# Last-key value projection packed into one PSUM bank, and the first MLP row transposes moved earlier at the end of the self-attention phase

A Trainium2 kernel in raw Bass, reviewed for correctness before it was run.

## The reference

~~~python
import numpy as np
import jax
import jax.numpy as jnp
def _softmax(x, axis=-1):
    return jax.nn.softmax(x, axis=axis)
def _gelu(x):
    return jax.nn.gelu(x, approximate=True)
def _silu(x):
    return jax.nn.silu(x)
def _sigmoid(x):
    return jax.nn.sigmoid(x)
def _layernorm(x, axis=-1, eps=1e-05):
    m = jnp.mean(x, axis=axis, keepdims=True)
    v = jnp.var(x, axis=axis, keepdims=True)
    return (x - m) / jnp.sqrt(v + eps)
def _scatter_add(tgt, idx, src, axis=0):
    return tgt.at[idx].add(src)
def _segment_sum(src, seg, n):
    return jax.ops.segment_sum(src, seg, n)
kernel_name = 'mk_perceiver_d1_seqx_r2_850773'
def setup_inputs(seed: int=0):
    np.random.seed(seed)
    _w = jnp.asarray
    def _rec_inputs():
        import jax
        import jax.numpy as jnp
        _rk = jax.random.key(seed)
        x = -0.0002928 + 1 * jax.random.normal(jax.random.fold_in(_rk, 1), (64, 32, 512), jnp.float32)
        _lenS = 32 - jax.random.randint(jax.random.fold_in(_rk, 7), (64,), 0, max(1, 32 // 4) + 1, jnp.int32)
        _lenS2 = 257 - jax.random.randint(jax.random.fold_in(_rk, 8), (64,), 0, max(1, 257 // 4) + 1, jnp.int32)
        _ctx_1024P = jax.random.normal(jax.random.fold_in(_rk, 11), (64, 16, 512), jnp.float32)
        _ctx_1024c = jax.random.dirichlet(jax.random.fold_in(_rk, 511), 0.3 * jnp.ones((16,), jnp.float32), (64, 257))
        _ctx_1024t = jnp.einsum('bsk,bkd->bsd', _ctx_1024c, _ctx_1024P)
        _ctx_1024t = _ctx_1024t * jax.lax.rsqrt(jnp.mean(jnp.square(_ctx_1024t)) + 1e-12) * 0.953939
        ctx_1024 = 4.13588e-05 + 0.999923 * (_ctx_1024t + 0.3 * jax.random.normal(jax.random.fold_in(_rk, 611), (64, 257, 512), jnp.float32))
        return (x, ctx_1024)
    x, ctx_1024 = _rec_inputs()
    def _L0_xattn_setup():
        import jax, jax.numpy as jnp
        import numpy as np
        DIM = 512
        NUM_HEADS = 16
        DIM_HEAD = 64
        INNER = NUM_HEADS * DIM_HEAD
        SCALE = DIM_HEAD ** (-0.5)
        def _layernorm(x, gamma, beta, eps=1e-05):
            mu = jnp.mean(x, axis=-1, keepdims=True)
            var = jnp.mean(jnp.square(x - mu), axis=-1, keepdims=True)
            return (x - mu) * jax.lax.rsqrt(var + eps) * gamma + beta
        key = jax.random.key(seed)
        ks = jax.random.split(key, 8)
        B, SQ, SK = (2, 1024, 2048)
        x = jax.random.normal(ks[0], (B, SQ, DIM), dtype=jnp.float32)
        context = jax.random.normal(ks[1], (B, SK, DIM), dtype=jnp.float32)
        ln_gamma = jnp.ones((DIM,), jnp.float32)
        ln_beta = jnp.zeros((DIM,), jnp.float32)
        w_q = jax.random.normal(ks[2], (DIM, INNER), dtype=jnp.float32) / np.sqrt(DIM)
        w_kv = jax.random.normal(ks[3], (DIM, 2 * INNER), dtype=jnp.float32) / np.sqrt(DIM)
        w_out = jax.random.normal(ks[4], (INNER, DIM), dtype=jnp.float32) / np.sqrt(INNER)
        b_out = jnp.zeros((DIM,), jnp.float32)
        gate = jnp.array([0.5], jnp.float32)
        return {'x': x, 'context': context, 'ln_gamma': ln_gamma, 'ln_beta': ln_beta, 'w_q': w_q, 'w_kv': w_kv, 'w_out': w_out, 'b_out': b_out, 'gate': gate}
    _L0_xattn_all = _L0_xattn_setup()
    _L0_xattn_in = {k: v for k, v in _L0_xattn_all.items() if k in ('ln_gamma', 'ln_beta', 'w_q', 'w_kv', 'w_out', 'b_out', 'gate')}
    del _L0_xattn_all
    def _L0_attn_setup():
        import jax, jax.numpy as jnp
        import numpy as np
        DIMS = 512
        HEADS = 16
        HEAD_DIM = DIMS // HEADS
        key = jax.random.key(seed)
        k_x, k_q, k_k, k_v = jax.random.split(key, 4)
        scale = 1.0 / np.sqrt(DIMS)
        return {'input_seq_embs': jax.random.normal(k_x, (4, 2048, DIMS), dtype=jnp.float32), 'W_Q': jax.random.normal(k_q, (DIMS, DIMS), dtype=jnp.float32) * scale, 'W_K': jax.random.normal(k_k, (DIMS, DIMS), dtype=jnp.float32) * scale, 'W_V': jax.random.normal(k_v, (DIMS, DIMS), dtype=jnp.float32) * scale}
    _L0_attn_all = _L0_attn_setup()
    _L0_attn_in = {k: v for k, v in _L0_attn_all.items() if k in ('W_Q', 'W_K', 'W_V')}
    del _L0_attn_all
    def _L0_ffn_setup():
        import jax, jax.numpy as jnp
        import numpy as np
        DIM = 512
        HIDDEN = 1536
        SCALE = 1.0 / 127.0
        def _dequant(w_int, dtype):
            return w_int.astype(dtype) * jnp.asarray(SCALE, dtype)
        key = jax.random.key(seed)
        k_x, k_g, k_u, k_d = jax.random.split(key, 4)
        x = jax.random.normal(k_x, (4, 1024, DIM), dtype=jnp.float32)
        w_gate = jax.random.randint(k_g, (HIDDEN, DIM), -127, 128, dtype=jnp.int32)
        w_up = jax.random.randint(k_u, (HIDDEN, DIM), -127, 128, dtype=jnp.int32)
        w_down = jax.random.randint(k_d, (DIM, HIDDEN), -127, 128, dtype=jnp.int32)
        return {'x': x, 'w_gate': w_gate, 'w_up': w_up, 'w_down': w_down}
    _L0_ffn_all = _L0_ffn_setup()
    _L0_ffn_in = {k: v for k, v in _L0_ffn_all.items() if k in ('w_gate', 'w_up', 'w_down')}
    del _L0_ffn_all
    return {'x': x, 'ctx_1024': ctx_1024, 'L0_xattn_ln_gamma': _L0_xattn_in['ln_gamma'], 'L0_xattn_ln_beta': _L0_xattn_in['ln_beta'], 'L0_xattn_w_q': _L0_xattn_in['w_q'], 'L0_xattn_w_kv': _L0_xattn_in['w_kv'], 'L0_xattn_w_out': _L0_xattn_in['w_out'], 'L0_xattn_b_out': _L0_xattn_in['b_out'], 'L0_xattn_gate': _L0_xattn_in['gate'], 'L0_attn_W_Q': _L0_attn_in['W_Q'], 'L0_attn_W_K': _L0_attn_in['W_K'], 'L0_attn_W_V': _L0_attn_in['W_V'], 'L0_ffn_w_gate': _L0_ffn_in['w_gate'], 'L0_ffn_w_up': _L0_ffn_in['w_up'], 'L0_ffn_w_down': _L0_ffn_in['w_down']}
def reference(x, ctx_1024, L0_xattn_ln_gamma, L0_xattn_ln_beta, L0_xattn_w_q, L0_xattn_w_kv, L0_xattn_w_out, L0_xattn_b_out, L0_xattn_gate, L0_attn_W_Q, L0_attn_W_K, L0_attn_W_V, L0_ffn_w_gate, L0_ffn_w_up, L0_ffn_w_down):
    import jax
    import jax.numpy as jnp
    def _L0_xattn_ref(x, context, ln_gamma, ln_beta, w_q, w_kv, w_out, b_out, gate):
        import jax, jax.numpy as jnp
        import numpy as np
        DIM = 512
        NUM_HEADS = 16
        DIM_HEAD = 64
        INNER = NUM_HEADS * DIM_HEAD
        SCALE = DIM_HEAD ** (-0.5)
        def _layernorm(x, gamma, beta, eps=1e-05):
            mu = jnp.mean(x, axis=-1, keepdims=True)
            var = jnp.mean(jnp.square(x - mu), axis=-1, keepdims=True)
            return (x - mu) * jax.lax.rsqrt(var + eps) * gamma + beta
        B, SQ, _ = x.shape
        SK = context.shape[1]
        xn = _layernorm(x, ln_gamma, ln_beta)
        q = (xn @ w_q).reshape(B, SQ, NUM_HEADS, DIM_HEAD)
        kv = context @ w_kv
        k, v = jnp.split(kv, 2, axis=-1)
        k = k.reshape(B, SK, NUM_HEADS, DIM_HEAD)
        v = v.reshape(B, SK, NUM_HEADS, DIM_HEAD)
        scores = jnp.einsum('bqhd,bkhd->bhqk', q * SCALE, k)
        attn = jax.nn.softmax(scores, axis=-1)
        out = jnp.einsum('bhqk,bkhd->bqhd', attn, v).reshape(B, SQ, INNER)
        out = out @ w_out + b_out
        return out * jnp.tanh(gate[0])
    def _L0_attn_ref(input_seq_embs, W_Q, W_K, W_V):
        import jax, jax.numpy as jnp
        import numpy as np
        DIMS = 512
        HEADS = 16
        HEAD_DIM = DIMS // HEADS
        B, L, d = input_seq_embs.shape
        H, hd = (HEADS, HEAD_DIM)
        Q = (input_seq_embs @ W_Q.T).reshape(B, L, H, hd)
        K = (input_seq_embs @ W_K.T).reshape(B, L, H, hd)
        V = (input_seq_embs @ W_V.T).reshape(B, L, H, hd)
        sK = jax.nn.softmax(jnp.swapaxes(K, -1, -2), axis=-1)
        tran_V = jnp.einsum('bldh,blhe->blde', sK, V)
        out = jnp.einsum('blhd,blde->blhe', jax.nn.softmax(Q, axis=-1), tran_V)
        return out.reshape(B, L, d)
    def _L0_ffn_ref(x, w_gate, w_up, w_down):
        import jax, jax.numpy as jnp
        import numpy as np
        DIM = 512
        HIDDEN = 1536
        SCALE = 1.0 / 127.0
        def _dequant(w_int, dtype):
            return w_int.astype(dtype) * jnp.asarray(SCALE, dtype)
        wg = _dequant(w_gate, x.dtype)
        wu = _dequant(w_up, x.dtype)
        wd = _dequant(w_down, x.dtype)
        gate = jnp.einsum('bsd,hd->bsh', x, wg)
        up = jnp.einsum('bsd,hd->bsh', x, wu)
        h = jax.nn.silu(gate) * up
        return jnp.einsum('bsh,dh->bsd', h, wd)
    x = x + _L0_xattn_ref(_layernorm(x, axis=-1), ctx_1024, L0_xattn_ln_gamma, L0_xattn_ln_beta, L0_xattn_w_q, L0_xattn_w_kv, L0_xattn_w_out, L0_xattn_b_out, L0_xattn_gate)
    x = x + _L0_attn_ref(_layernorm(x, axis=-1), L0_attn_W_Q, L0_attn_W_K, L0_attn_W_V)
    x = x + _L0_ffn_ref(_layernorm(x, axis=-1), L0_ffn_w_gate, L0_ffn_w_up, L0_ffn_w_down)
    return x
_drawn_inputs = setup_inputs
def setup_inputs(seed=0):
    import zlib
    import numpy as np
    out = dict(_drawn_inputs(seed))
    spreads = {'L0_xattn_ln_gamma': (1.0, 0.55),
     'L0_xattn_ln_beta': (0.0, 0.578),
     'L0_xattn_b_out': (0.0, 0.1)}
    factors = {}
    for name, (base, spread) in spreads.items():
        noise = np.random.default_rng([zlib.crc32(name.encode()), seed]).standard_normal(out[name].shape)
        drawn = base * np.exp(spread * noise) if base else spread * noise
        out[name] = jnp.asarray(drawn.astype(out[name].dtype))
    for name, factor in factors.items():
        out[name] = (out[name] * factor).astype(out[name].dtype)
    return out
~~~

## The kernel before

This version passed the check below.

Parts that the change does not touch are left out, as marked.

~~~python
from contextlib import ExitStack
from dataclasses import dataclass
import concourse.bass as bass
from concourse import mybir
ALU = mybir.AluOpType
ACT = mybir.ActivationFunctionType
F32 = mybir.dt.float32
F32R = mybir.dt.float32r
AX_X = mybir.AxisListType.X
P = 128
EPS = 1e-5
class Count:
    def __init__(self, sem, per, credit=0):
        self.sem, self.per, self.credit = sem, per, credit
    def at(self, turn, n):
        first = turn if isinstance(turn, int) else turn.min_val
        assert first * self.per + self.credit + n > 0
        return turn * self.per + (self.credit + n)
class Chain:
    def __init__(self, eng, sem, turn, per, before=0):
        self.eng, self.sem, self.turn, self.per, self.n = eng, sem, turn, per, before
    def step(self, ins):
        self.n += 1
        ins.then_inc(self.sem, 1)
        self.eng.wait_ge(self.sem, self.turn * self.per + self.n)
class Scope:
    def __init__(self, nc, ctx, name):
        self.nc, self.ctx, self.name = nc, ctx, name
    def sb(self, name, shape, dt=F32):
        return self.ctx.enter_context(self.nc.sbuf_tensor(f"{self.name}_{name}", shape, dt, align_bytes=64))
    def pair(self, name, shape):
        return self.sb(name + "_hi", shape, F32R), self.sb(name + "_lo", shape, F32R)
    def psum(self):
        return self.ctx.enter_context(self.nc.psum_tensor(f"{self.name}_ps", [P, 8, 512], F32))
    def sem(self, name):
        return self.ctx.enter_context(self.nc.semaphore(f"{self.name}_{name}"))
# ... lines 37 to 44 left out
class WeightSplit:
    RING = 6
# ... lines 47 to 84 left out
def project_queries(nc, ahead, q_stored, x, gamma, beta, wq, q_dram, identity, scale):
    tokens, dim = x.shape
    inner = wq.shape[1]
    DC, PAIRS, TT = dim // P, inner // P, 4
    N = TT * P
    TURNS = tokens // N
    with ExitStack() as ctx:
# ... lines 92 to 113 left out
        DVE_STEPS, SCALED = 5, 3
# ... lines 115 to 121 left out
        def _(sp):
# ... lines 123 to 134 left out
            sp.dma_start(ahead.wk[:, :, :], ahead.wk_src).then_inc(early, 16)
            sp.dma_start(ahead.w_v[:, :, :], ahead.wv_src).then_inc(early, 16)
            sp.dma_start(ahead.raw_T[:, :, :], ahead.T_src).then_inc(early, 16)
            sp.dma_start(ahead.raw_n[:, :, :], ahead.n_src).then_inc(early, 16)
# ... lines 139 to 189 left out
        def _(act):
# ... lines 191 to 193 left out
            def high_x(t):
                for c in range(DC):
                    act.wait_ge(affine_done.sem, affine_done.at(t, c + 1))
                    act.activation(xT[t % 2][0][:, c, :], affine[:, c, :], ACT.Copy).then_inc(xhi_done.sem, 1)
            high_x(0)
            for t in range(TURNS):
# ... lines 200 to 203 left out
                for j in range(PAIRS):
                    act.wait_ge(q_ready.sem, q_ready.at(t, j + 1))
                    if j % 2 == 0:
                        act.wait_ge(q_stored[j // 2].sem, q_stored[j // 2].at(t, 0))
                    act.activation(q[:, j, :], ps[:, 4 + j % 4, :], ACT.Copy, scale=scale).then_inc(q_done.sem, 1)
                    if j % 2 == 0 and j > 0:
                        store(j // 2 - 1)
# ... lines 211 to 239 left out
def cross_attention(nc, ctx, ps, ident, hw, ahead, q_stored, ctx_nat, ctx_T, last_T, q_dram, v_dram, o_hi, o_lo, identity, heads):
    B, SK, dim = ctx_nat.shape
    inner = v_dram.shape[1]
    DC, PAIRS = dim // P, inner // P
    tokens = q_dram.shape[2]
    SQ = tokens // B
    GB = P // SQ
    TURNS = B // GB
    Q_TURNS = tokens // (4 * P)
    KT = SK // P
    SKE = SK + 1
    HT = P // SQ
    TILES = heads // HT
    BLOCKS = KT * P // SQ
    HE = inner // heads
# ... lines 255 to 271 left out
    S_BANK, M_BANK = (0, 1, 2, 5), (6, 7)
    O_BANK = (6, 7)
    A, B2, C = (0, 1), (2, 5), (3, 4)
    FOLD_BANK = (A, B2, C, A, B2, C, C, B2)
    FOLD_AFTER = {3: 2, 4: 4, 5: 6, 6: 12, 7: 10}
    FIRST_FOLD_BANK = (A, B2, C, M_BANK, A, B2, C, M_BANK)
    FIRST_FOLD_AFTER = {4: 2, 5: 4, 6: 6, 7: 8}
# ... lines 279 to 286 left out
    max_done, exp_done = s.count("max_done", GB * TILES), s.count("exp_done", GB * TILES)
    share_done, probs_ready = s.count("share_done", GB * TILES), s.count("probs_ready", GB * TILES)
    last_ready, last_turned = s.count("last_ready", GB), s.count("last_turned", 1)
    turned = s.count("turned", GB * TILES)
    moved = s.count("moved", 16 * HT * GB)
    pT_hi, pT_lo = s.count("pT_hi", GB * KT), s.count("pT_lo", GB * KT)
    last_kept = s.count("last_kept", 1)
    mixed, mix_kept = s.count("mixed", GB * DC), s.count("mix_kept", GB * DC)
    o_ready = s.count("o_ready", 2, 2)
    o_hi_done, o_lo_done = s.count("o_hi_done", 2), s.count("o_lo_done", 2, 2)
    o_stored = s.count("o_stored", 64, 32)
    l_loaded, v_ready, v_copied, v_stored = s.sem("l_loaded"), s.sem("v_ready"), s.sem("v_copied"), s.sem("v_stored")
    all_last, lT = mix[0:B, 0, 0:2, :], mix[:, 1, 0, 0:DC * B].rearrange("p (c b) -> p c b", c=DC)
    slots = [wk[:, j, :] for j in range(PAIRS)]
    slots += [a[:, :, :].rearrange("p j n -> p (j n)")[:, h * dim:(h + 1) * dim] for a in (q, raw_T) for h in range(2)]
    RING, PIECES = len(slots), len(hw.pieces)
    w_loaded = [s.sem(f"w_loaded{i}") for i in range(RING)]
    w_hi_done, w_lo_done = s.sem("w_hi_done"), [s.sem("w_lo_pool"), s.sem("w_lo_dve")]
    def w_low(eng, numbers):
        for n in numbers:
            eng.wait_ge(w_hi_done, n + 1)
            eng.tensor_tensor(hw.pieces[n][2], slots[n % RING], f32(hw.pieces[n][1]), ALU.subtract)\
                .then_inc(w_lo_done[n % 2], 1)
    def place(h):
        at = h % HT * TILES + h // HT
# ... lines 312 to 318 left out
    def sync(sp, first_loads):
# ... lines 320 to 352 left out
        def turn(t, more):
# ... lines 354 to 383 left out
            if more:
# ... lines 385 to 388 left out
                load_T(t, GB + 3)
            else:
                load_w(range(RING + 4, PIECES))
            store_out(t, 1)
        for done in (q_loaded, T_loaded, n_loaded):
            sp.sem_inc(done.sem, 16)
        sp.dma_start(ident[:, :], identity).then_inc(ident_loaded, 16)
        sp.dma_start(lT, last_T.rearrange("(c p) b -> p c b", p=P)).then_inc(l_loaded, 16)
        for g in range(HT):
            sp.dma_start(own[g * SQ:(g + 1) * SQ, :], identity[0:SQ, 0:GB]).then_inc(own_loaded, 16)
        sp.wait_ge(cleared, 1)
        for b in range(2):
            sp.wait_ge(Tlo_done.sem, Tlo_done.at(0, b + 1))
            load_T(0, b + 1)
        exchange(0, 0)
        sp.wait_ge(nlo_done.sem, nlo_done.at(0, 1))
        load_n(0, 1)
        sp.wait_ge(Tlo_done.sem, Tlo_done.at(0, 3))
        load_T(0, 3)
        for done in q_stored:
            sp.wait_ge(done.sem, done.at(Q_TURNS, 0))
        sp.wait_ge(v_stored, 16)
        with sp.Fori(0, TURNS - 1) as t:
            turn(t, True)
        turn(TURNS - 1, False)
    def gpsimd(pool, first_bias):
        def low_T(t, b):
            pool.wait_ge(Thi_done.sem, Thi_done.at(t, b + 1))
            pool.tensor_tensor(cT[b % 2][1][:, :, 0:SK], raw_T[:, :, :], f32(cT[b % 2][0][:, :, 0:SK]),
                               ALU.subtract).then_inc(Tlo_done.sem, 1)
        def low_n(t, b):
            pool.wait_ge(nhi_done.sem, nhi_done.at(t, b + 1))
            pool.tensor_tensor(cn[b % 2][1][:, :, :], raw_n[:, :, :], f32(cn[b % 2][0][:, :, :]),
                               ALU.subtract).then_inc(nlo_done.sem, 1)
# ... lines 423 to 430 left out
        def turn(t, more):
# ... lines 432 to 438 left out
            if more:
# ... lines 440 to 443 left out
                low_T(t, GB + 2)
            else:
                pool.wait_ge(scores_ready.sem, scores_ready.at(t, GB * TILES))
                w_low(pool, range(0, 16, 2))
# ... lines 448 to 461 left out
    def tensor(pe):
# ... lines 463 to 465 left out
                pe.wait_ge(q_loaded.sem, q_loaded.at(t, 16 * (ahead + 1)))
            if after:
                pe.wait_ge(fold_lo.sem, fold_lo.at(t, 2 * PAIRS * ahead + after))
            for c in range(DC):
                for h in range(2):
                    r = slice(h * HE, (h + 1) * HE)
                    mm = pe.matmul(ps[:, banks[h], c * P:(c + 1) * P], wk[r, j, c * P:(c + 1) * P],
                                   q[r, j, :], start=True, stop=True)
            mm.then_inc(fold_ready.sem, 1)
        def last_values():
            pe.wait_ge(l_loaded, 16)
            pe.wait_ge(fold_lo.sem, fold_lo.at(0, 2 * PAIRS))
            for h in range(2):
                for c in range(DC):
                    mm = pe.matmul(ps[0:B, M_BANK[h], :], lT[:, c, :], w_v[:, c, h * 512:(h + 1) * 512],
                                   start=c == 0, stop=c == DC - 1)
                mm.then_inc(v_ready, 1)
        def score_tile(b, i):
            for c in range(DC):
                mm = three(pe, ps[:, S_BANK[i], 0:SKE], [a[:, c, b, i * P:(i + 1) * P] for a in fold],
                           [a[:, c, :] for a in cT[b % 2]], c == 0, c == DC - 1)
            mm.then_inc(scores_ready.sem, 1)
        def first_scores(t, ahead, i):
            pe.wait_ge(fold_lo.sem, fold_lo.at(t, 2 * PAIRS * ahead + ((8, 8, 16, 16) if ahead else (10, 10, 12, 16))[i]))
            if i == 0:
                pe.wait_ge(Tlo_done.sem, Tlo_done.at(t, GB * ahead + 1))
            score_tile(0, i)
        def scores(t, b):
            pe.wait_ge(Tlo_done.sem, Tlo_done.at(t, b + 1))
# ... lines 495 to 497 left out
        def mix_chunk(t, b, c):
            if c == 0:
                pe.wait_ge(nlo_done.sem, nlo_done.at(t, b + 1))
            if b == 0 and c == 0:
                pe.wait_ge(v_copied, 1)
            if b > 0 or c >= 2:
                pe.wait_ge(mix_kept.sem, mix_kept.at(t, b * DC + c - 1))
            else:
                pe.wait_ge(o_lo_done.sem, o_lo_done.at(t, 0))
            for k in range(KT):
                if c == 0:
                    pe.wait_ge(pT_lo.sem, pT_lo.at(t, b * KT + k + 1))
                mm = three(pe, ps[:, M_BANK[c % 2], :], [a[:, k, c * P:(c + 1) * P] for a in cn[b % 2]],
                           [a[:, k, :] for a in pT[b % 2]], k == 0, k == KT - 1)
            mm.then_inc(mixed.sem, 1)
# ... lines 513 to 567 left out
    def vector(dve, first_bias):
# ... lines 569 to 594 left out
        def keep_mix(t, b, c):
            dve.wait_ge(mixed.sem, mixed.at(t, b * DC + c + 1))
            dve.tensor_copy(mix[:, c, b, :], ps[:, M_BANK[c % 2], :]).then_inc(mix_kept.sem, 1)
        def low_fold(t, ahead, j):
            for h in range(2):
# ... lines 600 to 615 left out
            dve.tensor_tensor(o[1][:, :, :], ps[:, O_BANK[m], :].rearrange("p (j n) -> p j n", n=P),
                              f32(o[0][:, :, :]), ALU.subtract).then_inc(o_lo_done.sem, 1)
        def turn(t, more):
            row_max(t, 1, 0)
            row_max(t, 1, 1)
            split_probs(t, 0)
            invert(t, 1, 0)
            row_max(t, 1, 2)
            invert(t, 1, 1)
            row_max(t, 1, 3)
            invert(t, 1, 2)
            invert(t, 1, 3)
            dve.wait_ge(v_stored, 16)
            keep_mix(t, 0, 0)
            turn_tiles(t, 1, (0,))
            keep_mix(t, 0, 1)
            turn_tiles(t, 1, (1, 2, 3))
            keep_mix(t, 0, 2)
            keep_mix(t, 0, 3)
            row_max(t, 2, 0)
            row_max(t, 2, 1)
            invert(t, 2, 0)
            split_probs(t, 1)
            row_max(t, 2, 2)
            invert(t, 2, 1)
# ... lines 641 to 700 left out
    def scalar(act, first_tanh):
        def high_T(t, b):
            act.wait_ge(T_loaded.sem, T_loaded.at(t, 16 * (b + 1)))
            if b >= 2:
                act.wait_ge(scores_ready.sem, scores_ready.at(t, (b - 1) * TILES))
            act.activation(cT[b % 2][0][:, :, 0:SK], raw_T[:, :, :], ACT.Copy).then_inc(Thi_done.sem, 1)
        def high_n(t, b):
            act.wait_ge(n_loaded.sem, n_loaded.at(t, 16 * (b + 1)))
            if b >= 2:
                act.wait_ge(mixed.sem, mixed.at(t, (b - 1) * DC))
            act.activation(cn[b % 2][0][:, :, :], raw_n[:, :, :], ACT.Copy).then_inc(nhi_done.sem, 1)
        def exps(t, b, tiles):
            for i in tiles:
# ... lines 714 to 720 left out
        def high_probs(t, b):
# ... lines 722 to 724 left out
            for k in range(KT):
                act.activation(pT[b % 2][0][:, k, :], prob_T[:, k, :], ACT.Copy).then_inc(pT_hi.sem, 1)
        def high_fold(t, ahead, j):
            act.wait_ge(fold_ready.sem, fold_ready.at(t, PAIRS * ahead + j + 1))
# ... lines 729 to 732 left out
        def w_high(numbers):
            for n in numbers:
                act.wait_ge(w_loaded[n % RING], 16 * (n // RING + 1))
                if n == 0:
                    act.wait_ge(scores_ready.sem, scores_ready.at(TURNS - 1, GB * TILES))
                act.activation(hw.pieces[n][1], slots[n % RING], ACT.Copy).then_inc(w_hi_done, 1)
        def high_out(t, m):
            act.wait_ge(o_ready.sem, o_ready.at(t, m + 1))
# ... lines 741 to 743 left out
        def turn(t, more):
# ... lines 745 to 762 left out
            if more:
                for j in range(3, 6):
                    high_fold(t, 1, j)
                high_T(t, 5)
            else:
                w_high(range(RING))
            high_out(t, 0)
            if more:
# ... lines 771 to 774 left out
                high_T(t, GB + 2)
            else:
                w_high(range(RING, 16))
                first_tanh()
            high_out(t, 1)
            if not more:
                w_high(range(16, PIECES))
        act.sem_inc(o_stored.sem, 32)
        high_T(0, 0)
        for j in range(PAIRS):
            high_fold(0, 0, j)
        high_T(0, 1)
        exps(0, 0, range(TILES))
        for done in q_stored:
            act.wait_ge(done.sem, done.at(Q_TURNS, 0))
        high_n(0, 0)
        high_T(0, 2)
        act.wait_ge(v_ready, 2)
        act.activation(all_last, ps[0:B, M_BANK[0]:M_BANK[0] + 2, :], ACT.Copy).then_inc(v_copied, 1)
        act.wait_ge(v_copied, 1)
        act.dma_start(v_dram.rearrange("b (h n) -> b h n", h=2), all_last).then_inc(v_stored, 16)
        with act.Fori(0, TURNS - 1) as t:
            turn(t, True)
        turn(TURNS - 1, False)
    def late_weights(dve):
        w_low(dve, range(17, PIECES, 2))
    return Programs(sync=sync, gpsimd=gpsimd, tensor=tensor, vector=vector, scalar=scalar), \
        AfterCross(mixed=mixed, turned=turned, last_ready=last_ready, o_stored=o_stored, w_lo_done=w_lo_done,
                   late_weights=late_weights, last=TURNS - 1, batches=GB)
class Ahead:
    def __init__(self, nc, ctx, ctx_nat, ctx_T, wkT, wv, turn):
        s = Scope(nc, ctx, "e")
        B, SK, dim = ctx_nat.shape
        inner = wv.shape[1]
        DC, PAIRS, KT = dim // P, inner // P, SK // P
        self.start = aligned(nc.sbuf_base)
        self.wk, self.wk_src = s.sb("wk", [P, PAIRS, dim]), wkT.rearrange("(j p) d -> p j d", p=P)
        self.w_v, self.wv_src = s.sb("wv", [P, DC, inner]), wv.rearrange("(c p) n -> p c n", p=P)
        self.raw_T, self.T_src = s.sb("raw_T", [P, DC, SK]), ctx_T[0].rearrange("(c p) k -> p c k", p=P)
        self.raw_n = s.sb("raw_n", [P, KT, dim])
# ... lines 815 to 852 left out
def heads_and_mlp(nc, ctx, ps, ident, start, cross, ahead, hw, x, bias, gate, o_hi, o_lo, x2, identity, same_token, wg, wu, wd, out, scale):
    tokens, dim = x.shape
    PAIRS, DC, TT = o_hi.shape[0], dim // P, 4
    TURNS = tokens // (TT * P)
    H, HD = 16, dim // 16
    R, G, HALVES = P // HD, 4, 2
    HP = P // HALVES
    GT = HP // H
    hidden = wg.shape[1]
    HC, N, LAST = hidden // P, TT * P, TURNS * TT - 1
# ... lines 863 to 894 left out
    CHUNKS, PER = hidden // dim, dim // P
# ... lines 896 to 925 left out
    FIRST, RING, SOON = gate_up_at[0], len(raw), 3
    LATER = {k: range(a, b) for k, (a, b) in enumerate(((8, 10), (10, 16), (16, 22), (22, 28), (28, 34), (34, 36)))}
    assert FIRST == 8 and len(pieces) == 36
    Y, Q, XT, K, V, VT, DOTS = 0, 0, 1, 2, 3, 3, 4
    OUT, LAST_OUT = (6, 7), (0, 1)
    once, power_set, tanh_done, bias_done = s.sem("once"), s.sem("power_set"), s.sem("tanh_done"), s.sem("bias_done")
    in_loaded = [s.count(f"in_loaded{i}", 48 * TT // 2) for i in range(2)]
    NORM_STEPS, SOFTMAX_STEPS = 2, 5
    DVE_STEPS = (NORM_STEPS + SOFTMAX_STEPS) * TT
    DVE_BEFORE = 3 * NORM_STEPS + 2 * SOFTMAX_STEPS - 3
# ... lines 936 to 964 left out
    M_XT, GATE, UP = 4, 4, 5
    def there(t, i):
        return not isinstance(t, int) or 0 <= t * TT + i < TURNS * TT
    def tile_of(t, i):
        return t * TT + i if isinstance(t, int) else None
    def all_steps(eng, step):
# ... lines 971 to 1059 left out
    def gpsimd(pool):
# ... lines 1061 to 1080 left out
        def spread(t):
            pool.wait_ge(m_var_ready.sem, m_var_ready.at(t, 1))
            pool.tensor_tensor(m_rstd[:, :], m_shifted[:, :], power[:, :], ALU.pow).then_inc(m_rstd_done.sem, 1)
        pool.sem_inc(x2_done.sem, 4)
        for done in x2_stored:
# ... lines 1086 to 1092 left out
    def tensor(pe):
        def project(t, i, k, bank, done):
            for c in range(DC):
                mm = three(pe, ps[:, bank, :], [a[:, c * P:(c + 1) * P] for a in xT],
                           [a[c] for a in w3[k]], c == 0, c == DC - 1)
            mm.then_inc(done.sem, 1)
        def step(t, i):
            if tile_of(t, i) == 0:
                add_out(t, 1, DOTS)
            if there(t, i):
                pe.wait_ge(normed.sem, normed.at(t, i + 1))
                for c in range(DC):
                    mm = pe.transpose(ps[:, XT, c * P:(c + 1) * P], xn[:, 0, c * P:(c + 1) * P], ident[:, :])
                mm.then_inc(x_turned.sem, 1)
            if there(t, i + 1) and tile_of(t, i) != 0:
                if there(t, i - 1):
                    pe.wait_ge(q_shift.sem, q_shift.at(t, i))
                add_out(t, i + 1, Y)
            if there(t, i):
                pe.wait_ge(xlo_done.sem, xlo_done.at(t, i + 1))
                pe.wait_ge(o_done.sem, o_done.at(t, i - 1))
                if tile_of(t, i) == 0:
                    weights_done(16)
                project(t, i, 1, K, k_ready)
            if tile_of(t, i) == LAST:
                turn_rows(0, 0, XT)
            if there(t, i - 1):
                turn_v(t, i)
                products(t, i, DOTS)
            if tile_of(t, i) == LAST:
                turn_rows(0, 1, XT)
            if there(t, i):
                if there(t, i + 1):
                    pe.wait_ge(x1_done.sem, x1_done.at(t, i + 2))
                project(t, i, 0, Q, q_ready)
                if tile_of(t, i) == LAST:
                    turn_rows(0, 2, XT)
                if tile_of(t, i) == 0:
                    weights_done(20)
                pe.wait_ge(rows_done.sem, rows_done.at(t, i))
                project(t, i, 2, V, v_ready)
            if tile_of(t, i) == LAST:
                turn_rows(0, 3, XT)
            if there(t, i - 1):
                if there(t, i):
                    pe.wait_ge(k_shift.sem, k_shift.at(t, i + 1))
                weighted(t, i, OUT)
        def weights_done(pieces):
            for done in cross.w_lo_done:
                pe.wait_ge(done, pieces // 2)
        def add_out(t, i, bank):
            pe.wait_ge(in_loaded[i % 2].sem, in_loaded[i % 2].at(t, 48 * (i // 2 + 1)))
            for j in range(PAIRS):
                mm = three(pe, ps[:, bank, :], [a[:, j, :] for a in oT[i % 2]], [a[j] for a in wo], j == 0, j == PAIRS - 1)
            mm.then_inc(y_ready.sem, 1)
        def turn_v(t, i):
# ... lines 1149 to 1151 left out
            mm.then_inc(v_turned.sem, 1)
        def products(t, i, bank):
            pe.wait_ge(qT_done.sem, qT_done.at(t, i))
            pe.wait_ge(kT_done.sem, kT_done.at(t, i))
            for u in range(G):
                for f in range(HALVES):
                    at = slice((2 * u + f) * HP, (2 * u + f + 1) * HP)
                    for r in range(R):
                        g = slice(r * HD, (r + 1) * HD)
                        mm = pe.matmul(ps[f * HP:(f + 1) * HP, bank + r, u * HP:(u + 1) * HP], kT[g, at], qT[g, at],
                                       start=True, stop=True)
                        if u == G - 1 and f == HALVES - 1:
                            mm.then_inc(dots_ready.sem, 1)
        def weighted(t, i, banks):
            pe.wait_ge(masked.sem, masked.at(t, R * i))
            pe.wait_ge(rows_done.sem, rows_done.at(t, i))
            pe.sem_inc(attended, 1)
            for u in range(G):
                for f in range(HALVES):
                    at = slice(f * HP, (f + 1) * HP)
                    for r in range(R):
                        to = ps[r * HD:(r + 1) * HD, banks[f], 0:G * HP].rearrange("p (h g t) -> p h g t", g=G, t=GT)
                        mm = pe.matmul(to[:, :, u, :], v_rows[at, u, r, :], weights[at, r, u * HP:(u + 1) * HP],
                                       start=True, stop=True)
            mm.then_inc(out_ready.sem, 1)
        def turn_rows(of_turn, c, bank):
            if c == 0:
                pe.wait_ge(m_normed.sem, m_normed.at(of_turn, 1))
            if bank == XT and c > 0:
                pe.wait_ge(m_xlo.sem, m_xlo.at(of_turn, c))
            for i in range(TT):
                mm = pe.transpose(ps[:, bank, i * P:(i + 1) * P], m_xn[:, i, c * P:(c + 1) * P], ident[:, :])
            mm.then_inc(m_turned.sem, 1)
        def first(t):
            return isinstance(t, int) and t == 0
        def gate_up(t, k, half):
            if first(t) and half == 0 and k == 0:
                pe.wait_ge(first_lo, FIRST)
            elif first(t) and half == 0 and k % PER == 0:
                pe.wait_ge(w_lo, gate_up_at[k // PER] - FIRST)
            if k >= 2:
                pe.wait_ge(h_done.sem, h_done.at(t, k - 1))
            w, bank, done = ((w_g, GATE, gate_ready), (w_u, UP, up_ready))[half]
            n, col = k // PER, slice(k % PER * P, k % PER * P + P)
            for c in range(DC):
                if k == 0 and half == 0:
                    pe.wait_ge(m_xlo.sem, m_xlo.at(t, c + 1))
                mm = three(pe, ps[:, bank + 2 * (k % 2), :], [a[:, c, col] for a in w[n]],
                           [a[:, c, :] for a in m_xT], c == 0, c == DC - 1)
            mm.then_inc(done.sem, 1)
# ... lines 1202 to 1214 left out
        def turn(t, more):
            for k in range(HC):
# ... lines 1217 to 1222 left out
                if first(t) and k == 0:
# ... lines 1224 to 1226 left out
                    products(TURNS - 1, TT, 0)
                if first(t) and k == 1:
                    pe.wait_ge(o_done.sem, o_done.at(TURNS - 1, TT))
                if k > 0:
                    down(t, k - 1)
            if more:
                pe.wait_ge(h_done.sem, h_done.at(t, HC - 1))
                turn_rows(t + 1, 0, M_XT)
                turn_rows(t + 1, 1, M_XT + 1)
            down(t, HC - 1)
            if more:
                pe.wait_ge(h_done.sem, h_done.at(t, HC))
                turn_rows(t + 1, 2, M_XT + 2)
                turn_rows(t + 1, 3, M_XT + 3)
        weights_done(PAIRS)
        all_steps(pe, step)
        turn(0, True)
        with pe.Fori(1, TURNS - 1) as t:
            turn(t, True)
        turn(TURNS - 1, False)
    def first_tanh(act):
        act.wait_ge(once, 48)
        act.activation(tanh_b[:, :], gate_b[:, :], ACT.Tanh).then_inc(tanh_done, 1)
    def scalar(act):
        def step(t, i):
            if there(t, i):
                act.wait_ge(x_turned.sem, x_turned.at(t, i + 1))
                act.activation(xT[0][:, :], ps[:, XT, :], ACT.Copy).then_inc(xhi_done.sem, 1)
            if tile_of(t, i) == LAST:
                high_rows(0, 0, XT)
            if tile_of(t, i) in (0, 1):
                first_high(range(0, SOON) if i == 0 else range(SOON, FIRST))
            if there(t, i - 1):
                keep_v(t, i)
            if tile_of(t, i) == LAST:
                high_rows(0, 1, XT)
            if there(t, i):
                for src, shift, done in ((ks, k_shift, k_exp), (qs, q_shift, q_exp)):
                    act.wait_ge(shift.sem, shift.at(t, i + 1))
                    act.activation(src[:, :], src[:, :], ACT.Exp).then_inc(done.sem, 1)
                    if tile_of(t, i) == LAST:
                        high_rows(0, 2 if src is ks else 3, XT)
        def keep_v(t, i):
            act.wait_ge(v_turned.sem, v_turned.at(t, i))
            act.activation(v_rows[:, :, :, :], ps[:, VT, :].rearrange("p (g r e) -> p g r e", g=G, r=R), ACT.Copy)\
                .then_inc(rows_done.sem, 1)
        def first_high(numbers):
            for n in numbers:
                scaled = raw[n % RING][:, :].bitcast(F32)
                act.wait_ge(w_loaded[n % RING], 16 * (n // RING + 1))
                act.activation(scaled, raw[n % RING][:, :], ACT.Copy, scale=scale).then_inc(first_scaled, 1)
                act.wait_ge(first_scaled, n + 1)
                act.activation(pieces[n][1], scaled, ACT.Copy).then_inc(first_hi, 1)
        def high_w(numbers):
            for n in numbers:
                act.wait_ge(w_loaded[n % RING], 16 * (n // RING + 1))
                act.activation(pieces[n][1], raw[n % RING][:, :], ACT.Copy, scale=scale).then_inc(w_hi, 1)
        def high_rows(of_turn, c, bank):
            act.wait_ge(m_turned.sem, m_turned.at(of_turn, c + 1))
            act.activation(m_xT[0][:, c, :], ps[:, bank, :], ACT.Copy).then_inc(m_xhi.sem, 1)
        def turn(t, more):
            for k in range(HC):
# ... lines 1289 to 1295 left out
                if k >= 2:
                    act.wait_ge(down_done.sem, down_done.at(t, k - 1))
                act.activation(h[k % 2][0][:, :], h32[:, :], ACT.Copy).then_inc(hhi_done.sem, 1)
                if tile_of(t, 0) == 0:
                    high_w(LATER.get(k, ()))
# ... lines 1301 to 1314 left out
    def vector(dve):
# ... lines 1316 to 1343 left out
            dve.tensor_tensor(by_head(ks[:, :]), by_head(ks[:, :]), each_element(inv[:, H:]), ALU.mult)
            chain.step(dve.tensor_tensor(by_head(qs[:, :]), by_head(qs[:, :]), each_head(inv[:, 0:H]), ALU.mult))
            dve.transpose(by_group(kT[:, :]), blocks(ks[:, :])).then_inc(kT_done.sem, 1)
            dve.transpose(by_group(qT[:, :]), blocks(qs[:, :])).then_inc(qT_done.sem, 1)
        def step(t, i, chain):
            if there(t, i):
                dve.wait_ge(xhi_done.sem, xhi_done.at(t, i + 1))
                dve.tensor_tensor(xT[1][:, :], ps[:, XT, :], f32(xT[0][:, :]), ALU.subtract)\
                    .then_inc(xlo_done.sem, 1)
            if there(t, i - 1):
                normalise(t, i - 1, chain)
            if tile_of(t, i) == LAST:
                low_rows(0, 0, XT)
            if there(t, i + 1):
                n = i + 1
                dve.wait_ge(y_ready.sem, y_ready.at(t, n + 1))
                dve.wait_ge(biased.sem, biased.at(t, n + 1))
                dve.wait_ge(x2_done.sem, x2_done.at(t, n - 3))
                dve.scalar_tensor_tensor(x1[n % 4][:, :], ps[:, DOTS if tile_of(t, n) == 1 else Y, :], tanh_b[:, 0:1], xin[n % 2][:, :], ALU.mult,
                                         ALU.add).then_inc(x1_done.sem, 1)
                dve.wait_ge(x1_done.sem, x1_done.at(t, n + 1))
                src = x1[n % 4][:, :].rearrange("p (i d) -> p i d", i=1)
                norm_moments(dve, chain, src, stats, moments, shifted, 1, var_ready)
            if there(t, i):
                shift_k(t, i, chain)
            if tile_of(t, i) == LAST:
                low_rows(0, 1, XT)
            if there(t, i + 1):
                dve.wait_ge(rstd_done.sem, rstd_done.at(t, n + 1))
                norm_scale(dve, xn, src, moments, rstd, 1).then_inc(normed.sem, 1)
                if tile_of(t, n) == 0:
                    cross.late_weights(dve)
            if there(t, i - 1):
                mask_products(t, i - 1, DOTS)
            if there(t, i):
                shift_q(t, i, chain)
                if tile_of(t, i) == LAST:
                    low_rows(0, 2, XT)
                dve.wait_ge(v_ready.sem, v_ready.at(t, i + 1))
                dve.transpose(by_group(vT[:, :]), blocks(ps[:, V, :])).then_inc(vT_done.sem, 1)
            if tile_of(t, i) == LAST:
                low_rows(0, 3, XT)
            if there(t, i - 1):
                turn_out(t, i - 1, OUT)
            prepare(tile_of(t, i))
        def mask_products(t, i, bank):
            for r in range(R):
                dve.wait_ge(dots_ready.sem, dots_ready.at(t, R * i + r + 1))
                dve.tensor_tensor(weights[:, r, 0:G * HP].rearrange("p (u n) -> p u n", u=G),
                                  ps[:, bank + r, 0:G * HP].rearrange("p (u n) -> p u n", u=G),
                                  mask[:, 0:HP].rearrange("p (u n) -> p u n", u=1).to_broadcast([P, G, HP]),
                                  ALU.mult).then_inc(masked.sem, 1)
# ... lines 1396 to 1400 left out
                .then_inc(o_done.sem, 1)
        m_first = Chain(dve, m_chain, 0, M_STEPS)
        def prepare(n):
            if n == 10:
                dve.wait_ge(m_x_loaded.sem, m_x_loaded.at(0, 16))
            if n in (10, 11):
                for i in (0, 1) if n == 10 else (2, 3):
                    ins = dve.bn_stats(m_stats[:, i, :], m_xn[:, i, :])
                if n == 11:
                    m_first.step(ins)
            if n == 12:
                rows_moments(m_first)
            if n in (13, 14):
                if n == 13:
                    dve.wait_ge(m_rstd_done.sem, m_rstd_done.at(0, 1))
                for i in (0, 1) if n == 13 else (2, 3):
                    ins = dve.tensor_scalar(m_xn[:, i, :], m_xn[:, i, :], m_moments[:, i, 0:1], m_rstd[:, i:i + 1],
                                            ALU.subtract, ALU.mult)
                if n == 14:
                    ins.then_inc(m_normed.sem, 1)
        def rows_moments(chain):
            dve.memset(m_shifted[:, :], EPS)
            for i in range(TT):
                ins = dve.bn_aggr(m_moments[:, i, :], m_stats[:, i, :])
            chain.step(ins)
            dve.tensor_tensor(m_shifted[:, :], m_shifted[:, :], m_moments[:, :, 1], ALU.add).then_inc(m_var_ready.sem, 1)
        def low_rows(of_turn, c, bank):
            dve.wait_ge(m_xhi.sem, m_xhi.at(of_turn, c + 1))
            dve.tensor_tensor(m_xT[1][:, c, :], ps[:, bank, :], f32(m_xT[0][:, c, :]), ALU.subtract).then_inc(m_xlo.sem, 1)
        def low_w(numbers):
            for n in numbers:
                dve.wait_ge(w_hi, n - FIRST + 1)
                dve.scalar_tensor_tensor(pieces[n][2], raw[n % RING][:, :], scale, f32(pieces[n][1]), ALU.mult,
                                         ALU.subtract).then_inc(w_lo, 1)
        def turn(t, more, chain, heads):
            for k in range(HC):
                if k == 5 and more:
                    dve.wait_ge(m_x_loaded.sem, m_x_loaded.at(t, 32))
                    for i in range(TT):
                        ins = dve.bn_stats(m_stats[:, i, :], m_xn[:, i, :])
                    chain.step(ins)
                    rows_moments(chain)
                if k == 7 and more:
                    dve.wait_ge(m_rstd_done.sem, m_rstd_done.at(t, 2))
                    norm_scale(dve, m_xn, m_xn, m_moments, m_rstd, TT).then_inc(m_normed.sem, 1)
                if heads and k == 0:
                    normalise(TURNS - 1, TT - 1, heads)
                dve.wait_ge(sig_done.sem, sig_done.at(t, k + 1))
                dve.tensor_tensor(gated[:, :], ps[:, GATE + 2 * (k % 2), :], sig[:, :], ALU.mult)\
                    .then_inc(gated_done.sem, 1)
                if heads and k == 1:
                    turn_out(TURNS - 1, TT - 1, LAST_OUT)
                dve.wait_ge(gated_done.sem, gated_done.at(t, k + 1))
# ... lines 1454 to 1509 left out
def build(nc, x, ctx_nat, ctx_T, last_T, gamma, beta, wq, wkT, wv, w_out, b_out, gate, aq, ak, av, wg, wu, wd,
# ... lines 1511 to 1513 left out
    B = ctx_nat.shape[0]
    def scratch(name, shape, dt=F32):
        return nc.dram_tensor(name, shape, dt, kind="Internal").ap()
# ... lines 1517 to 1520 left out
    HEADS = 16
# ... lines 1522 to 1556 left out
def kernel(**inputs):
# ... lines 1558 to 1566 left out
    laid = {
# ... lines 1568 to 1586 left out
        "same_token": np.tile(np.kron(np.ones((heads, heads), np.float32), np.eye(4, dtype=np.float32)), (2, 1)),
# ... lines 1588 to 1591 left out
    aps = {k: nc.dram_tensor(k, v.shape, mybir.dt.from_np(v.dtype), kind="ExternalInput").ap() for k, v in laid.items()}
    out = nc.dram_tensor("out", [B * SQ, dim], F32, kind="ExternalOutput").ap()
# ... lines 1594 to 1597 left out
~~~

## The change

The value projection of each batch's last key now puts its two 512-column halves on partitions 0–63 and 64–127 of one PSUM bank. The two column tiles can then overlap on the PE, and one 128-partition copy evacuates both before two stores to `v_dram`. At the last self-attention tile the first MLP row transposes start sooner: chunk 0 goes into bank `Y`, which has no `add_out` to hold there, and chunk 1 follows in `XT` without waiting for chunk 0's split. The normalisation of the first MLP rows is finished in `prepare(13)`, so that `m_normed` is up before the last step begins.

~~~diff
--- before.py
+++ after.py
@@ -295,9 +295,9 @@
     o_ready = s.count("o_ready", 2, 2)
     o_hi_done, o_lo_done = s.count("o_hi_done", 2), s.count("o_lo_done", 2, 2)
     o_stored = s.count("o_stored", 64, 32)
     l_loaded, v_ready, v_copied, v_stored = s.sem("l_loaded"), s.sem("v_ready"), s.sem("v_copied"), s.sem("v_stored")
-    all_last, lT = mix[0:B, 0, 0:2, :], mix[:, 1, 0, 0:DC * B].rearrange("p (c b) -> p c b", c=DC)
+    all_last, lT = mix[0:2 * B, 0, 0, :], mix[:, 1, 0, 0:DC * B].rearrange("p (c b) -> p c b", c=DC)
     slots = [wk[:, j, :] for j in range(PAIRS)]
     slots += [a[:, :, :].rearrange("p j n -> p (j n)")[:, h * dim:(h + 1) * dim] for a in (q, raw_T) for h in range(2)]
     RING, PIECES = len(slots), len(hw.pieces)
     w_loaded = [s.sem(f"w_loaded{i}") for i in range(RING)]
@@ -406,9 +406,9 @@
         sp.wait_ge(Tlo_done.sem, Tlo_done.at(0, 3))
         load_T(0, 3)
         for done in q_stored:
             sp.wait_ge(done.sem, done.at(Q_TURNS, 0))
-        sp.wait_ge(v_stored, 16)
+        sp.wait_ge(v_stored, 32)
         with sp.Fori(0, TURNS - 1) as t:
             turn(t, True)
         turn(TURNS - 1, False)
     def gpsimd(pool, first_bias):
@@ -474,13 +474,14 @@
             mm.then_inc(fold_ready.sem, 1)
         def last_values():
             pe.wait_ge(l_loaded, 16)
             pe.wait_ge(fold_lo.sem, fold_lo.at(0, 2 * PAIRS))
-            for h in range(2):
-                for c in range(DC):
-                    mm = pe.matmul(ps[0:B, M_BANK[h], :], lT[:, c, :], w_v[:, c, h * 512:(h + 1) * 512],
+            for c in range(DC):
+                for h in range(2):
+                    mm = pe.matmul(ps[h * B:(h + 1) * B, M_BANK[0], :], lT[:, c, :], w_v[:, c, h * 512:(h + 1) * 512],
                                    start=c == 0, stop=c == DC - 1)
-                mm.then_inc(v_ready, 1)
+                    if c == DC - 1:
+                        mm.then_inc(v_ready, 1)
         def score_tile(b, i):
             for c in range(DC):
                 mm = three(pe, ps[:, S_BANK[i], 0:SKE], [a[:, c, b, i * P:(i + 1) * P] for a in fold],
                            [a[:, c, :] for a in cT[b % 2]], c == 0, c == DC - 1)
@@ -624,9 +625,9 @@
             invert(t, 1, 1)
             row_max(t, 1, 3)
             invert(t, 1, 2)
             invert(t, 1, 3)
-            dve.wait_ge(v_stored, 16)
+            dve.wait_ge(v_stored, 32)
             keep_mix(t, 0, 0)
             turn_tiles(t, 1, (0,))
             keep_mix(t, 0, 1)
             turn_tiles(t, 1, (1, 2, 3))
@@ -789,11 +790,12 @@
             act.wait_ge(done.sem, done.at(Q_TURNS, 0))
         high_n(0, 0)
         high_T(0, 2)
         act.wait_ge(v_ready, 2)
-        act.activation(all_last, ps[0:B, M_BANK[0]:M_BANK[0] + 2, :], ACT.Copy).then_inc(v_copied, 1)
+        act.activation(all_last, ps[0:2 * B, M_BANK[0], :], ACT.Copy).then_inc(v_copied, 1)
         act.wait_ge(v_copied, 1)
-        act.dma_start(v_dram.rearrange("b (h n) -> b h n", h=2), all_last).then_inc(v_stored, 16)
+        for h in range(2):
+            act.dma_start(v_dram[:, h * 512:(h + 1) * 512], all_last[h * B:(h + 1) * B, :]).then_inc(v_stored, 16)
         with act.Fori(0, TURNS - 1) as t:
             turn(t, True)
         turn(TURNS - 1, False)
     def late_weights(dve):
@@ -1103,8 +1105,10 @@
                 pe.wait_ge(normed.sem, normed.at(t, i + 1))
                 for c in range(DC):
                     mm = pe.transpose(ps[:, XT, c * P:(c + 1) * P], xn[:, 0, c * P:(c + 1) * P], ident[:, :])
                 mm.then_inc(x_turned.sem, 1)
+            if tile_of(t, i) == LAST:
+                turn_rows(0, 0, Y)
             if there(t, i + 1) and tile_of(t, i) != 0:
                 if there(t, i - 1):
                     pe.wait_ge(q_shift.sem, q_shift.at(t, i))
                 add_out(t, i + 1, Y)
@@ -1114,15 +1118,15 @@
                 if tile_of(t, i) == 0:
                     weights_done(16)
                 project(t, i, 1, K, k_ready)
             if tile_of(t, i) == LAST:
-                turn_rows(0, 0, XT)
+                turn_rows(0, 1, XT)
             if there(t, i - 1):
                 turn_v(t, i)
                 products(t, i, DOTS)
-            if tile_of(t, i) == LAST:
-                turn_rows(0, 1, XT)
             if there(t, i):
+                if tile_of(t, i) == LAST:
+                    pe.wait_ge(m_xlo.sem, m_xlo.at(0, 1))
                 if there(t, i + 1):
                     pe.wait_ge(x1_done.sem, x1_done.at(t, i + 2))
                 project(t, i, 0, Q, q_ready)
                 if tile_of(t, i) == LAST:
@@ -1176,9 +1180,9 @@
             mm.then_inc(out_ready.sem, 1)
         def turn_rows(of_turn, c, bank):
             if c == 0:
                 pe.wait_ge(m_normed.sem, m_normed.at(of_turn, 1))
-            if bank == XT and c > 0:
+            if bank == XT and c > 1:
                 pe.wait_ge(m_xlo.sem, m_xlo.at(of_turn, c))
             for i in range(TT):
                 mm = pe.transpose(ps[:, bank, i * P:(i + 1) * P], m_xn[:, i, c * P:(c + 1) * P], ident[:, :])
             mm.then_inc(m_turned.sem, 1)
@@ -1252,9 +1256,9 @@
             if there(t, i):
                 act.wait_ge(x_turned.sem, x_turned.at(t, i + 1))
                 act.activation(xT[0][:, :], ps[:, XT, :], ACT.Copy).then_inc(xhi_done.sem, 1)
             if tile_of(t, i) == LAST:
-                high_rows(0, 0, XT)
+                high_rows(0, 0, Y)
             if tile_of(t, i) in (0, 1):
                 first_high(range(0, SOON) if i == 0 else range(SOON, FIRST))
             if there(t, i - 1):
                 keep_v(t, i)
@@ -1352,9 +1356,9 @@
                     .then_inc(xlo_done.sem, 1)
             if there(t, i - 1):
                 normalise(t, i - 1, chain)
             if tile_of(t, i) == LAST:
-                low_rows(0, 0, XT)
+                low_rows(0, 0, Y)
             if there(t, i + 1):
                 n = i + 1
                 dve.wait_ge(y_ready.sem, y_ready.at(t, n + 1))
                 dve.wait_ge(biased.sem, biased.at(t, n + 1))
@@ -1363,12 +1367,12 @@
                                          ALU.add).then_inc(x1_done.sem, 1)
                 dve.wait_ge(x1_done.sem, x1_done.at(t, n + 1))
                 src = x1[n % 4][:, :].rearrange("p (i d) -> p i d", i=1)
                 norm_moments(dve, chain, src, stats, moments, shifted, 1, var_ready)
+            if tile_of(t, i) == LAST:
+                low_rows(0, 1, XT)
             if there(t, i):
                 shift_k(t, i, chain)
-            if tile_of(t, i) == LAST:
-                low_rows(0, 1, XT)
             if there(t, i + 1):
                 dve.wait_ge(rstd_done.sem, rstd_done.at(t, n + 1))
                 norm_scale(dve, xn, src, moments, rstd, 1).then_inc(normed.sem, 1)
                 if tile_of(t, n) == 0:
@@ -1409,16 +1413,14 @@
                 if n == 11:
                     m_first.step(ins)
             if n == 12:
                 rows_moments(m_first)
-            if n in (13, 14):
-                if n == 13:
-                    dve.wait_ge(m_rstd_done.sem, m_rstd_done.at(0, 1))
-                for i in (0, 1) if n == 13 else (2, 3):
+            if n == 13:
+                dve.wait_ge(m_rstd_done.sem, m_rstd_done.at(0, 1))
+                for i in range(TT):
                     ins = dve.tensor_scalar(m_xn[:, i, :], m_xn[:, i, :], m_moments[:, i, 0:1], m_rstd[:, i:i + 1],
                                             ALU.subtract, ALU.mult)
-                if n == 14:
-                    ins.then_inc(m_normed.sem, 1)
+                ins.then_inc(m_normed.sem, 1)
         def rows_moments(chain):
             dve.memset(m_shifted[:, :], EPS)
             for i in range(TT):
                 ins = dve.bn_aggr(m_moments[:, i, :], m_stats[:, i, :])
~~~

## The check

The check is the build for the chip, then a run in the instruction-level simulator with its race detector on. The run must end, and the outputs must be finite and agree with the reference within bounds. The ways it can end:

A. it passes
B. a data race: two accesses to the same memory (SBUF, PSUM or DRAM) that nothing orders, a PSUM bank conflict among them
C. a semaphore race: a wait that different increments can meet, or an increment or clear that is not ordered with a wait and can change what the wait sees
D. deadlock or hang: instructions wait on each other for ever, whether the build finds the cycle, the simulator stops, or the run times out
E. NaN or inf turns up in an output or on the way
F. wrong values: finite, but they differ from the reference by more than the check allows
G. a read of memory that was never written or still holds another tile's data, or an access out of bounds
H. the build refuses the kernel: no space, an operand or instruction that the hardware rules do not allow, or a check of the builder such as low-precision accumulation
I. the chip stops the program with an error

## The review, before the run

Sizes: B=64, SQ=32, dim=512, inner=1024. In the heads phase tokens=2048, TT=4, TURNS=4 and LAST=15.

**Last-key values**
- The matmul writes `ps[h * B:(h + 1) * B, M_BANK[0], :]`, so h=0 covers quadrants 0–1 and h=1 covers quadrants 2–3. Two accumulation groups are open at once in bank 6. The Trainium skill's PSUM page says a start flag clears bits only over the quadrants written, so neither group loses its partial sum.
- `v_ready` gets one increment per half, each on its c=3 matmul, and ACT waits for 2.
- PE reuses bank 6 in `mix_chunk(0,0,0)`, which waits for `v_copied`. Bank 7 is now free of this work.
- `all_last` is `mix[0:128, 0, 0, :]` and `lT` is in `mix[:, 1, 0, :]`, so they are disjoint.
- Two DMAs add 16 each to `v_stored`. The SP and DVE waits shown became 32, which only both complete stores can meet. `keep_mix` overwrites `mix` after that wait.
- Shapes agree: [64, 512] on both sides of each store.

**Step 15, bank XT**
- `turn_rows(0, 1, XT)` dropped its `m_xlo` wait. It follows the K block's `xlo_done.at(t, i + 1)` = 16, so both readers of the x transpose have finished. Safe.
- Chunks 2 and 3 still wait for `m_xlo` 2 and 3. Safe.

**Step 15, bank Y (bank 0, the same bank as Q)**
- After chunk 0, `project(t, i, 0, Q, q_ready)` waits for `m_xlo.at(0, 1)`. DVE's `low_rows(0, 0, Y)` follows ACT's `m_xhi`, so both reads of bank 0 are finished. Safe.
- Before chunk 0, bank 0 holds Q of tile 14. PE wrote it in step 14, and DVE reads it in `shift_q` of step 14. In ordinary steps the next writer of bank 0 is `add_out(t, i + 1, Y)`, preceded by `pe.wait_ge(q_shift.sem, q_shift.at(t, i))`. At step 15 `there(t, i + 1)` is false, so both that wait and `add_out` are skipped. The new `turn_rows(0, 0, Y)` sits before them and has no `q_shift` wait of its own.

PE's waits after it writes Q of tile 14, and what each proves about DVE:
- `rows_done` = 15 comes from ACT's `keep_v` in step 14, before that step's exps. It reaches only `q_shift` of tile 13.
- `k_shift` = 15 comes from `shift_k` of tile 14, earlier in DVE's step.
- `masked` = 56 comes from `mask_products` of tile 13, issued just before `shift_q` of tile 14.
- `normed` = 16 is issued in DVE step 14 before `mask_products`, so also before `shift_q`.
- `m_normed` = 1 is now issued in `prepare(13)`, at the end of DVE step 13. Previously `prepare(14)` issued it, after `shift_q` of tile 14, and that would have ordered the two.
- `o_done.at(t, i - 1)` would prove it, since `turn_out` of tile 13 follows `shift_q` of tile 14 on DVE. In PE order it now comes after the transposes into Y.

So no wait orders the PE transposes into bank 0 after the DVE read of Q for tile 14. Usually V's twelve matmuls and `weighted` give DVE time, but that is timing and not order. If DVE is late, Q is overwritten before its softmax shift and both engines are in one bank. Before the change, bank 0's next writer was project Q of tile 15, behind the `o_done` wait.

**Other checks**
- No cycle in step 15: DVE's `low_rows(0, 1)` needs ACT's second copy, which needs `turn_v`. PE reaches `turn_v` without needing anything later from DVE. `m_normed` arrives one step earlier than before.
- `m_turned`, `m_xhi` and `m_xlo` are still incremented once per chunk, in order 0 to 3.
- The merged `prepare(13)` still waits for `m_rstd_done` and increments `m_normed` once, on the last of four in-order instructions.
- The MLP calls of `turn_rows` use banks 4–7, so the `c > 1` edit does not reach them.

Least trust: `turn_rows(0, 0, Y)` in PE's `step`.

A 7%, B 86%, C 1%, D 2%, E 0.5%, F 2%, G 0.5%, H 1%, I 0%.

Forecast: B

## The result

The version failed with a data race.

~~~text
PsumBankConflict: PSUM bank conflict (core 0): PE WRITE(s_ps) and the earlier DVE READ(s_ps) both use PSUM bank 0, partitions 0-31, and nothing orders them: the earlier instruction is DVE instruction #1993 and engine PE is only synchronized with DVE instructions through #1991. Two engines may not access one 2048-byte PSUM bank within the same 32-partition quadrant at the same time, reads included and whether or not their bytes overlap (here partitions 0-127 on DVE and 0-127 on PE): the bank is one single-ported RAM per partition and the hardware does not arbitrate. On trn2 the NEFF runs to completion and NRT reports TRAINIUM_NC_ERROR_TYPE_PSUM_COLLISION (NRT_EXEC_COMPLETED_WITH_ERR, code 1004), a colliding read can return corrupted data and a colliding Activation or DVE write is mostly dropped; measured for every pairing of a PE write, an Activation read or write and a DVE read or write in one block, clean across quadrants and across banks. Order the two with a semaphore wait, or put them on different banks. (neuron-cc's scheduler fences such pairs, in a pass concourse does not run; Tile serializes the accesses to each PSUM bank.)
Prior Instruction I-7600 : DVE TensorTensor wait:S[a_dve_chain]>=104 out=[dt.float32@a_qs_1042_set:[[512, 128], [1, 512]]] in=[dt.float32@s_ps_set:[[4096, 128], [1, 512]], dt.float32@a_qmax_1067_set:[[16, 128], [1, 16], [0, 32]]] op=AluOpType.subtract  update:S[a_q_shift]++1
Current Instruction I-4737 :  PE Matmult wait:S[f_normed]>=1 out=[dt.float32@s_ps_set:[[4096, 128], [1, 128]]] in=[dt.float32@s_ident_set:[[128, 128], [1, 128]], dt.float32@a_m_xn_1080_set:[[2048, 128], [1, 128]]] start_tensor_calc=True stop_tensor_calc=True is_transpose=True tile_size=(128, 128) tile_position=(0, 0) 
~~~

## The repair

A later version passed the same check. Against the failing version:

~~~diff
--- before.py
+++ after.py
@@ -1101,18 +1101,19 @@
         def step(t, i):
             if tile_of(t, i) == 0:
                 add_out(t, 1, DOTS)
             if there(t, i):
                 pe.wait_ge(normed.sem, normed.at(t, i + 1))
                 for c in range(DC):
                     mm = pe.transpose(ps[:, XT, c * P:(c + 1) * P], xn[:, 0, c * P:(c + 1) * P], ident[:, :])
                 mm.then_inc(x_turned.sem, 1)
             if tile_of(t, i) == LAST:
+                pe.wait_ge(q_shift.sem, q_shift.at(t, i))
                 turn_rows(0, 0, Y)
             if there(t, i + 1) and tile_of(t, i) != 0:
                 if there(t, i - 1):
                     pe.wait_ge(q_shift.sem, q_shift.at(t, i))
                 add_out(t, i + 1, Y)
             if there(t, i):
                 pe.wait_ge(xlo_done.sem, xlo_done.at(t, i + 1))
                 pe.wait_ge(o_done.sem, o_done.at(t, i - 1))
                 if tile_of(t, i) == 0:
~~~

## Why

The fault is in PE's `step` at tile 15 (`LAST`). The change placed `turn_rows(0, 0, Y)` ahead of the block that used to protect bank `Y`, with no `q_shift` wait of its own. `Y, Q, XT, K, V, VT, DOTS = 0, 0, 1, 2, 3, 3, 4` makes `Y` and `Q` the same bank 0.

In step 14 PE runs `project(t, i, 0, Q, q_ready)` into bank 0. DVE reads that bank in `shift_q(t, i, chain)` of its own step 14. Ordinarily the next PE write there is `add_out(t, i + 1, Y)`, behind `pe.wait_ge(q_shift.sem, q_shift.at(t, i))`. Both lie under `if there(t, i + 1) and tile_of(t, i) != 0:`. At step 15 `there(t, i + 1)` is false, so neither runs.

The tool names exactly this pair. The current instruction is a PE transpose of `m_xn` into bank 0 with `wait:S[f_normed]>=1`, which is the `c == 0` wait in `turn_rows`. The prior one is a DVE subtract from PSUM with `update:S[a_q_shift]++1`.

Its `wait:S[a_dve_chain]>=104` identifies the tile. `NORM_STEPS, SOFTMAX_STEPS = 2, 5` and `DVE_BEFORE = 3 * NORM_STEPS + 2 * SOFTMAX_STEPS - 3` fit two chain steps per normalised tile, two per pair of shifts and three per `normalise`. After step s that is 2(s+2) + 2(s+1) + 3s. It gives 13 at s=1, which equals `DVE_BEFORE`, and 32 + 30 + 42 = 104 at s=14. The last chained step of DVE step 14 is in `shift_q`, so the read is that of Q of tile 14. The split of five into two and three is inferred, because those bodies are left out in whole or in part.

The tool says PE was synchronized through DVE #1991 and the read is #1993. In code order, `shift_q` of step 14 follows `mask_products` of tile 13. PE's latest proof about DVE is `masked` = 56 in `weighted`, which covers the last of those products. That fits #1991, with one `shift_q` instruction between it and the subtract, but the numbering itself is not printed.

The `m_normed` wait did not help, because the same change moved its increment from `prepare(14)` to `prepare(13)`. At the end of DVE step 14 it would have followed `shift_q` of tile 14; at the end of step 13 it precedes it. Before the change, bank 0 was next written in step 15 by the projection of Q, after `pe.wait_ge(o_done.sem, o_done.at(t, i - 1))`. `turn_out` of tile 13 comes after `shift_q` of tile 14 on DVE, so that wait ordered the reuse.

The repair adds one line before `turn_rows(0, 0, Y)`: `pe.wait_ge(q_shift.sem, q_shift.at(t, i))`. At tile 15 it asks for 15 increments, and the fifteenth is the reported subtract itself. PE therefore cannot write the bank until the read has completed. This cures the race rather than silencing the check. The DVE read does not depend on anything PE does after that wait, and the repaired version ran to its end.

The repair touches nothing else. The packed last-key values, the two stores with `v_stored` 32, the changed `m_xlo` waits and the merged `prepare(13)` therefore all passed unchanged.

The evidence does not settle whether the two accesses overlapped in simulated time, or whether the failing run would have produced wrong numbers.

## On a chip

It could do real harm: the Trainium skill's PSUM page says two engines in one bank and quadrant at once raise `PSUM_COLLISION`, with mostly wrong data for a colliding read, and the tool message says that such a read can return corrupted data. If PE ran fully ahead, the code shows DVE would read transposed MLP rows instead of Q. Whether chip timing would bring the two together is not shown.

## The review in hindsight

The review named the place, the pair of instructions and the letter. The deciding step was to ask what still guards bank 0 when `there(t, i + 1)` is false, and to see that the `q_shift` wait vanishes together with `add_out`. It then listed each PE wait after Q of tile 14 and placed each matching increment against `shift_q` of that tile on DVE. The entry on `m_normed` mattered most: it showed that moving the increment to `prepare(13)` took away the one wait that would have ordered the transposes. The tool's "synchronized with DVE instructions through #1991" agrees with its finding that `masked` reaches only to just before `shift_q`.

The remark that V's matmuls and `weighted` usually give DVE time is an unmeasured estimate, and the forecast does not rest on it.

## What to carry to other kernels

When a write moves into a PSUM bank because its usual tenant is absent on the last trip, check whether the wait guarding that bank disappeared with the tenant. List the writer's waits since the bank was last filled and place each increment in the reader's program order; one that fires before the read proves nothing about that read. Moving an increment earlier to start work sooner can also remove orderings that others got from its old place. Count bank aliases such as `Y` and `Q` by number, not by name.
